# A change to a kernel

A Trainium2 kernel in raw Bass. Each change is traced through the code before it is run; then its result is given, and at the end why.

## The inputs

From the reference program:

~~~python
kernel_name = 'mk_hybrid_d2_jaxref_r8_2926e0'
~~~

The reference program's inputs, by name, type and shape:

~~~text
L0_attn_a_x: float32 [1, 2048, 128]
L0_attn_a_w_qkv: float32 [384, 128]
L0_attn_a_w_out: float32 [128, 128]
L0_attn_a_q_norm_w: float32 [8]
L0_attn_a_k_norm_w: float32 [8]
L0_attn_b_W_qk: float32 [128, 256]
L0_attn_b_b_qk: float32 [256]
L0_attn_b_W_v: float32 [128, 256]
L0_attn_b_b_v: float32 [256]
L0_attn_b_W_g: float32 [128, 256]
L0_attn_b_b_g: float32 [256]
L0_attn_b_W_o: float32 [256, 128]
L0_attn_b_b_o: float32 [128]
L0_ffn_Win: float32 [128, 64]
L0_ffn_bin_: float32 [64]
L0_ffn_W1: float32 [64, 16]
L0_ffn_b1: float32 [64, 16]
L0_ffn_W2: float32 [64, 16]
L0_ffn_b2: float32 [64]
L0_ffn_Wout: float32 [64, 128]
L0_ffn_bout: float32 [128]
L1_attn_a_W_qkv: float32 [384, 128]
L1_attn_a_W_out: float32 [128, 128]
L1_attn_b_time_decay: float32 [128]
L1_attn_b_time_first: float32 [128]
L1_attn_b_time_mix_k: float32 [1, 1, 128]
L1_attn_b_time_mix_v: float32 [1, 1, 128]
L1_attn_b_time_mix_r: float32 [1, 1, 128]
L1_attn_b_Wk: float32 [128, 128]
L1_attn_b_Wv: float32 [128, 128]
L1_attn_b_Wr: float32 [128, 128]
L1_attn_b_Wo: float32 [128, 128]
L1_ffn_ln1_w: float32 [128]
L1_ffn_ln1_b: float32 [128]
L1_ffn_ln2_w: float32 [128]
L1_ffn_ln2_b: float32 [128]
L1_ffn_conv_w: float32 [128, 1, 3]
L1_ffn_attn_w: float32 [128, 384]
L1_ffn_proj_w: float32 [128, 128]
L1_ffn_router_w: float32 [128, 4]
L1_ffn_expert_wv: float32 [4, 128, 1024]
L1_ffn_expert_proj: float32 [4, 512, 128]
~~~

## The kernel

This version passes the check below. Parts that the changes do not touch are left out, as marked.

~~~python
# ... lines 1 to 3 stand in the diff
from contextlib import ExitStack
F32 = mybir.dt.float32
BF16 = mybir.dt.bfloat16
F32R = mybir.dt.float32r
I32 = mybir.dt.int32
ACT = mybir.ActivationFunctionType
ALU = mybir.AluOpType
AX = mybir.AxisListType
T, C, H = 2048, 128, 16
P = 128
NT = T // P
D = C // H
BANK = 512
QC = BANK // P
NQ = T // BANK
NEG = -1e30
PARTS = 2
KROWS = PARTS * PARTS * D
HROWS = 64
SHIFT = 2
VD = 16
HG = 4
NG = H // HG
PAIRS = HG // 2
GBUFS = 2
M0, INNER = 64, 16
E, DFF = 4, 512
# ... lines 31 to 33 left out
        self.sem, self.sent = sem, 0
    def at(self, n):
        return n + self.sent if self.sent else n
    def done(self, n):
        self.sent += n
class Kernel:
    def __init__(self, nc, ctx):
        self.nc, self.ctx, self.counters, self.count = nc, ctx, {}, 0
    def counter(self, name):
        if name not in self.counters:
            self.counters[name] = Counter(self.ctx.enter_context(self.nc.semaphore(name)))
        return self.counters[name]
    def sb(self, name, shape, dtype=F32, ctx=None):
        self.count += 1
        return (ctx or self.ctx).enter_context(self.nc.sbuf_tensor(f"{name}_{self.count}", shape, dtype))
    def ps(self, name, shape, ctx, dtype=F32):
        self.count += 1
        return ctx.enter_context(self.nc.psum_tensor(f"{name}_{self.count}", shape, dtype))
class Chain:
    def __init__(self, eng, counter):
        self.eng, self.counter, self.n = eng, counter, 0
    def __call__(self, ins):
        self.n += 1
        ins.then_inc(self.counter.sem, 1)
        self.eng.wait_ge(self.counter.sem, self.counter.at(self.n))
def bcast(ap, axis, n):
    a = ap.unsqueeze(axis)
    shape = list(a.shape)
    shape[axis] = n
    return a.broadcast_to(shape)
def rounded(ap):
    return ap.bitcast(F32R)
def head_rows(h):
    return slice(HROWS * (h % 2), HROWS * (h % 2) + HROWS)
def load_k(eng, tile, k_dram, g, cols, sig):
    rows = k_dram.rearrange("(g p i d) a t -> g i (d a) p t", p=PAIRS, i=2, d=D)
# ... lines 70 to 74 left out
    rows = q_dram.rearrange("a (g p i d) c t -> a g i (d c) p t", p=PAIRS, i=2, d=D)
# ... lines 76 to 89 left out
def store_queries(eng, parts_dram, c, copy, parts, sig):
    eng.dma_start(parts_dram[0][:, :, copy, c * BANK:(c + 1) * BANK].rearrange("a p t -> p a t"), parts[:, 0]).then_inc(sig.sem, 16)
# ... lines 92 to 96 left out
def load_stage(k, d, w):
    nc = k.nc
    with ExitStack() as ctx:
        maskf = k.sb("mask_f32", [P, P], F32, ctx)
        tp = k.ps("weight_t", [P, BANK], ctx)
        loaded, turned, kept = k.counter("loaded"), k.counter("weights_turned"), k.counter("weights_kept")
# ... lines 103 to 134 left out
                nc.vector.memset(w["mask_row"][:, 0:BANK - P], 0.0).then_inc(kept.sem, 1)
                nc.vector.tensor_copy(w["mask_row"][:, BANK - P:BANK], maskf[:]).then_inc(kept.sem, 1)
# ... lines 137 to 181 left out
    for half in range(2):
        at = slice(half * M0, half * M0 + M0)
# ... lines 184 to 218 left out
    def done(self):
        self.read.done(NQ)
        self.ready.done(NQ)
# ... lines 222 to 225 left out
        ins = k.nc.scalar.activation(out[:, i, :], src[:, i, :], ACT.Identity, bias=w["ln_shift"][:, 0, i:i + 1], scale=w["ln_rstd"][:, 0, i:i + 1])
    ins.then_inc(k.counter("first_norm").sem, 1)
class Norm:
    def __init__(self, k, w, src, dst, dst_t, banks, ctx, affine=None, order=tuple(range(NQ)), known=True, twice=False, conv=None, eps=1e-5):
        self.k, self.nc, self.w, self.src, self.dst, self.dst_t = k, k.nc, w, src, dst, dst_t
# ... lines 231 to 233 left out
        self.std, self.rstd, self.shift = (w["ln_" + n][:, 0:self.N] for n in ("std", "rstd", "shift"))
        self.step, self.var_ready, self.std_ready, self.scale_ready = (k.counter("ln_" + n) for n in ("step", "var", "std", "scale"))
        self.dve_rows, self.act_rows, self.turned, self.kept = (k.counter("ln_" + n) for n in ("dve_rows", "act_rows", "turned", "kept"))
# ... lines 237 to 240 left out
        chain = Chain(dve, self.step)
# ... lines 242 to 248 left out
        ins = nc.vector.tensor_scalar(std[:, 0], mv[:, :, 1], self.eps, None, ALU.add)
# ... lines 250 to 264 left out
        self.steps = chain.n
# ... lines 266 to 288 left out
        nc, at, cw = self.nc, q * BANK, self.w["conv_w"]
        chain = Chain(dve, self.conv_step)
        chain.n = 2 * q
# ... lines 292 to 307 left out
            ins = self.nc.tensor.transpose(self.banks[n][:, i * P:(i + 1) * P], self.dst[:, QC * q + i, :], self.w["ident"][:])
# ... lines 309 to 317 left out
    def done(self):
        self.step.done(self.steps)
        for sig in (self.var_ready, self.std_ready, self.scale_ready):
            sig.done(1)
        for sig in (self.dve_rows, self.act_rows, self.turned, self.kept):
            sig.done(NQ)
        if self.conv is not None:
            self.conv_step.done(2 * NQ)
            self.convolved.done(NQ)
# ... lines 327 to 330 left out
        turned, kept = k.counter("turned"), k.counter("turn_kept")
        units = [(src, dst, q) for src, dst in jobs for q in range(src.shape[1] // QC)]
# ... lines 333 to 348 left out
def output_stage(k, w, pairs, x, turns=(), norm=None):
    nc = k.nc
    with ExitStack() as ctx:
# ... lines 352 to 354 left out
        turned, kept = k.counter("turned"), k.counter("turn_kept")
        ready, used = k.counter("projected"), k.counter("project_kept")
        stats = RowStats(k, w, x)
        NP = len(pairs)
        units = [(pairs[m][0][:, QC * q:QC * q + QC, :], src_t[m][:, q * BANK:(q + 1) * BANK]) for q in range(NQ) for m in range(NP)]
# ... lines 360 to 369 left out
                        ins = nc.tensor.transpose(tp[:, n % 4, i * P:(i + 1) * P], units[n][0][:, i, :], w["ident"][:])
# ... lines 371 to 411 left out
def linear_project_stage(k, w, wgt, kk, v9, q_t, k_t, norm):
# ... lines 413 to 416 left out
    with ExitStack() as ctx:
        low = k.sb("elu_exp", [P, 2, BANK], F32, ctx)
# ... lines 419 to 424 left out
        turned, kept = k.counter("turned"), k.counter("turn_kept")
# ... lines 426 to 450 left out
                            ins = nc.tensor.transpose(tp[:, 2 * (c % 2) + s, i * P:(i + 1) * P], src[:, QC * c + i, :], w["ident"][:])
# ... lines 452 to 505 left out
def qkv_stage(k, w, jobs, qkv, parts_dram, mode, turned_sb, norm, loads=(), rows=None):
    nc = k.nc
    half = D // 2
    BANKS = 4
    units = [(job, i) for i in range(NT) for job in jobs]
    NU = len(jobs) * QC
    normed = mode == "norm"
    biased = jobs[0][2] is not None
    with ExitStack() as ctx:
# ... lines 515 to 522 left out
        ready, turned = k.counter("qk_ready"), k.counter("qk_turned")
        cut = [k.counter(f"part{a}_cut") for a in range(PARTS)]
# ... lines 525 to 527 left out
        step = k.counter("qk_step")
        stored = parts_stored(k)
        COPIES = PARTS if rows else 1
        NS = 16 * (COPIES + 1)
# ... lines 532 to 538 left out
        counts = []
# ... lines 540 to 547 left out
        with nc.Block() as block:
            @block.tensor
            def _(pe):
                def project(c):
                    norm.wait(pe, c)
                    for n in range(NU * c, NU * c + NU):
# ... lines 554 to 556 left out
                        width = chunks[0][1].shape[-1]
# ... lines 558 to 571 left out
                            ins = nc.tensor.matmul(tp[c % 2][:, s, i * P:(i + 1) * P], qkv[:, QC * c + i, s * C:(s + 1) * C], w["ident"][:],
                                                   start=False, stop=True, skip_group_check=True)
                    ins.then_inc(turned.sem, 1)
                def take_out(c, a):
                    pe.wait_ge(cut[a].sem, cut[a].at(c + 1))
                    for s in range(2):
                        if c == NQ - 1 and s == 1:
                            pe.wait_ge(keys_cut.sem, keys_cut.at(a + 1))
                        ins = nc.tensor.matmul(tp[c % 2][:, s, :], rounded(w["minus"][:]), rounded(parts[c][:, s, a, :]), start=False, stop=True, skip_group_check=True)
                    ins.then_inc(taken[a].sem, 1)
# ... lines 582 to 591 left out
            def _(act):
# ... lines 593 to 614 left out
                def part(c, a):
# ... lines 616 to 637 left out
            def _(dve):
# ... lines 639 to 660 left out
                def normalise(c):
# ... lines 662 to 664 left out
                    nc.vector.tensor_tensor(x, x, bcast(rms[:, c], 3, D), ALU.mult).then_inc(ready.sem, 1)
                def prepare(c):
                    if biased:
                        for u in range(NU * c, NU * c + NU):
                            (_, dst, bias), i = units[u]
                            dve.wait_ge(projected.sem, projected.at(u + 1))
                            nc.vector.tensor_tensor(dst[:, i, :], out[u % BANKS][:, 0:dst.shape[-1]], bias, ALU.add).then_inc(evacuated.sem, 1)
                    if normed:
                        mean_square(c)
                    dve.wait_ge(evacuated.sem, evacuated.at(NU * c + NU))
# ... lines 675 to 688 left out
                def keys_part(a):
                    if a == 0:
                        dve.wait_ge(turned.sem, turned.at(NQ))
                    else:
                        dve.wait_ge(taken[a - 1].sem, taken[a - 1].at(NQ))
                    nc.vector.tensor_copy(rounded(parts[NQ - 1][:, 1, a, :]), tp[(NQ - 1) % 2][:, 1]).then_inc(keys_cut.sem, 1)
# ... lines 695 to 707 left out
                counts.append(chain.n)
            @block.gpsimd
            def _(pool):
                with nc.allow_non_contiguous_dma(reason="per-channel vectors"):
                    for dst, src in loads:
                        pool.dma_start(dst, src).then_inc(loaded.sem, 16)
            @block.sync
            def _(sp):
                if rows:
                    pad_rows(sp, w, *rows, padded)
                for c in range(NQ - 1 if rows else NQ):
                    sp.wait_ge(cut[PARTS - 1].sem, cut[PARTS - 1].at(c + 1))
                    for copy in range(COPIES):
                        store_q(sp, c, copy)
                    if c < NQ - 1:
                        store_k(sp, c)
                    if rows and c == 1:
                        sp.wait_ge(stored[0].sem, stored[0].at(NS))
                        load_k(sp, rows[1], parts_dram[1], 0, slice(0, BANK), begun)
                        load_q(sp, rows[0], parts_dram[0], 0, slice(0, BANK), begun)
                for c in range(NQ - 1):
                    sp.wait_ge(stored[c].sem, stored[c].at(NS))
# ... lines 730 to 732 left out
        projected.done(len(units))
        evacuated.done(len(units))
        for sig in (ready, turned, *cut, *taken):
            sig.done(NQ)
        keys_cut.done(PARTS)
        for sig in stored:
            sig.done(NS)
        step.done(counts[0])
        norm.done()
        if normed:
            weighted.done(1)
            for sig in (squared, ms_ready, rms_ready):
# ... lines 745 to 790 stand in the diff
    with ExitStack() as ctx:
        uq, uk = ([first_rows[n], k.sb(f"group_{what}", [P, PAIRS, T], F32, ctx)] for n, what in enumerate("qk"))
# ... lines 793 to 802 stand in the diff
        sc = [k.ps(f"score{n}", [P, 2, BANK], ctx) for n in range(2)]
        acc = k.ps("pv", [P, BANK], ctx)
        loaded, begun = [k.counter(f"group_loaded{b}") for b in range(GBUFS)], [k.counter(f"block{c}_rows_loaded") for c in range(2)]
        cleared = [k.counter(f"shift_rows_cleared{b}") for b in range(GBUFS)]
        stored = parts_stored(k)
# ... lines 808 to 846 stand in the diff
                load_q(sp, uq[0], parts_dram[0], 0, slice(BANK, 2 * BANK), begun[1])
                for copy in range(PARTS - 1):
                    store_queries(sp, parts_dram, NQ - 1, copy, last_parts, stored[NQ - 1])
                load_shift(0)
                wait_parts(sp, stored)
                load_k(sp, uk[0], parts_dram[1], 0, OTHER_COLS, loaded[0])
# ... lines 853 to 859 stand in the diff
                        load_shift(what)
                    else:
# ... lines 862 to 875 stand in the diff
                nc.scalar.copy(v9[:, :, :, 0:D], v[:, :, 2 * C:3 * C].rearrange("p t (h d) -> p t h d", d=D)).then_inc(v_ready.sem, 1)
# ... lines 877 to 928 stand in the diff
                                pe.wait_ge(loaded[g % GBUFS].sem, loaded[g % GBUFS].at(loads_of(g)))
                            if u == 0:
                                pe.wait_ge(padded[0].sem, padded[0].at(NPADS * 16))
                            if g >= GBUFS:
# ... lines 933 to 965 stand in the diff
                        pe.wait_ge(out_copied.sem, out_copied.at(u))
                    for h in range(HG):
# ... lines 968 to 1042 stand in the diff
            sig.done(NPADS * 16)
        for b in range(GBUFS):
            loaded[b].done(loads_of(NG - GBUFS + b))
        for b in range(GBUFS):
# ... lines 1047 to 1060 stand in the diff
        if first_norm:
            k.counter("first_norm").done(NQ)
def spline_ffn_stage(k, w, xn_t, x, norm, copies=()):
    nc = k.nc
    HALF = T // 2
    ORDER = (0, 2, 1, 3)
    SLOTS = 8
    with ExitStack() as ctx:
        s2 = k.sb("spline_in", [P, 2, BANK], F32, ctx)
        knot = k.sb("spline_knot", [P, SLOTS, BANK], F32, ctx)
        g = k.sb("spline_sum", [P, 2, 2, 2, BANK], F32, ctx)
# ... lines 1072 to 1079 left out
        with nc.Block() as block:
            @block.tensor
            def _(pe):
                def feed(c):
                    for half in range(2):
                        norm.turn(pe, 2 * c + half)
                    for half in range(2):
                        norm.wait(pe, 2 * c + half)
                        ins = nc.tensor.matmul(sp_in[half * M0:half * M0 + M0, c, :], w["Win"][:],
                                               xn_t[:, half * HALF + c * BANK:half * HALF + (c + 1) * BANK], start=True, stop=True,
                                               tile_position=(0, half * M0))
                    ins.then_inc(fed.sem, 1)
                def project(c):
                    pe.wait_ge(whole.sem, whole.at(c + 1))
                    for half in range(2):
                        at = slice(half * M0, half * M0 + M0)
                        for i in range(QC):
                            ins = nc.tensor.matmul(out[:, 2 * half + c, i * P:(i + 1) * P], g[at, c, 0, (INNER // 2) % 2, i * P:(i + 1) * P], w["Wout"][at, :],
# ... lines 1098 to 1104 left out
            def _(act):
# ... lines 1106 to 1108 left out
                def bend(c, h):
# ... lines 1110 to 1114 left out
                    nc.scalar.activation(knot[:, n % SLOTS, :], s2[:, c, :], ACT.Relu, bias=w["b1"][:, h:h + 1],
                                         scale=w["W1"][:, h:h + 1]).then_inc(knots.sem, 1)
# ... lines 1117 to 1130 left out
            def _(sp):
                for dst, rows in copies:
                    sp.dma_start(dst.rearrange("(p a) c -> p (a c)", p=P), rows.rearrange("(p a) c -> p (a c)", p=P)).then_inc(copied.sem, 16)
# ... lines 1134 to 1136 left out
            def _(pool):
                norm.wait_read(pool)
                nc.gpsimd.tensor_tensor(x[:], x[:], bcast(w["bout"][:], 1, NT), ALU.add).then_inc(biased.sem, 1)
            @block.vector
            def _(dve):
                def add(c, h):
                    n = c * INNER + h
                    dve.wait_ge(knots.sem, knots.at(n + 1))
                    into = g[:, c, h % 2, (h // 2) % 2, :]
# ... lines 1146 to 1157 left out
                def complete(n):
                    dve.wait_ge(out_ready.sem, out_ready.at(n + 1))
                    q = ORDER[n]
                    part = x[:, QC * q:QC * q + QC, :]
# ... lines 1162 to 1190 left out
def chunk_stage(k, w, kk, v, q_t, k_t, width, keep, out, inner=True):
# ... lines 1192 to 1196 left out
    with ExitStack() as ctx:
# ... lines 1198 to 1203 left out
        if inner:
# ... lines 1205 to 1207 left out
            ot = k.sb("tile_out_turned", [P, BANK], F32, ctx)
            pv_ps = k.ps("tile_pv_ps", [P, BANK], ctx)
            st_ps = [k.ps(f"tile_scores_ps{n}", [P, BANK], ctx) for n in range(NB)]
        staged, masked, s_full = k.counter("tile_staged"), k.counter("tile_masked"), k.counter("tile_scored")
# ... lines 1212 to 1214 left out
        NS = 5 if inner else 1
        staged_k, staged_v = k.counter("tile_staged_k"), k.counter("tile_staged_v")
        with nc.Block() as block:
# ... lines 1218 to 1329 left out
            def _(act):
# ... lines 1331 to 1340 left out
                def take_out(i, par):
                    act.wait_ge(o_ready.sem, o_ready.at(i + 1))
                    nc.scalar.copy(out[:, bass.ds(i, 1), :], o_ps[par][:, 0:VW]).then_inc(o_used.sem, 1)
# ... lines 1344 to 1386 left out
        self.step, self.scaled = k.counter("scale_step"), k.counter("rows_scaled")
# ... lines 1388 to 1391 left out
        chain = Chain(dve, self.step)
# ... lines 1393 to 1398 left out
        self.steps = chain.n
    def done(self):
        self.step.done(self.steps)
        self.scaled.done(NQ)
def retention_heads_stage(k, w, v, parts_dram, part, diag, ret, gate, x):
    nc = k.nc
    LONG = 2 * BANK
    ACTU = [(i, 0, min(i * P, LONG)) for i in range(5, NT)]
    DVEU = []
    for i in range(1, NT):
        at = 0 if i < 5 else LONG
# ... lines 1410 to 1412 left out
    ND = NT // QC
# ... lines 1414 to 1423 left out
        ot = k.sb("own_out_turned", [P, BANK], F32, ctx)
# ... lines 1425 to 1513 left out
                def turn_out(h):
                    pe.wait_ge(o_copied.sem, o_copied.at(h + 1))
                    for j in range(NQ):
                        ins = nc.tensor.transpose(o_ps[:, j * P:(j + 1) * P], ot[:, j * P:(j + 1) * P], w["ident"][:])
                    ins.then_inc(o_turned.sem, 1)
# ... lines 1519 to 1560 left out
                def copy_out(h):
                    act.wait_ge(o_ready.sem, o_ready.at(h + 1))
                    if not isinstance(h, int) or h > 0:
                        act.wait_ge(o_turned.sem, o_turned.at(h))
                    nc.scalar.copy(ot[:], o_ps[:]).then_inc(o_copied.sem, 1)
# ... lines 1566 to 1584 left out
                def take_out(h):
                    dve.wait_ge(o_turned.sem, o_turned.at(h + 1))
                    o = o_ps[:].rearrange("p (t e) -> p t e", e=OW)
                    r = ret[:, :, bass.ds(h * VD, VD)]
                    nc.vector.tensor_tensor(r, o[:, :, 0:VD], r, ALU.add).then_inc(o_used.sem, 1)
                    nc.vector.tensor_copy(diag[:, bass.ds(h, 1), :], o[:, :, VD]).then_inc(o_used.sem, 1)
# ... lines 1591 to 1631 left out
        self.k, self.part, self.diag, self.ret, self.gate = k, part, diag, ret, gate
# ... lines 1633 to 1635 left out
        self.step, self.scaled = k.counter("scale_step"), k.counter("rows_scaled")
# ... lines 1637 to 1644 left out
        chain = Chain(dve, self.step)
# ... lines 1646 to 1662 left out
        self.steps = chain.n
    def done(self):
        self.step.done(self.steps)
        for sig in (self.squared, self.ms_ready, self.std_ready):
            sig.done(1)
        self.scaled.done(NQ)
# ... lines 1669 to 1677 left out
        grow, add, e1, e2, gap, top, low, seed, ln_low, sig, y_t = (
            k.sb(n, [P, T], F32, ctx) for n in ("carry_factor", "new_factor", "past_factor", "own_factor", "own_gap", "wkv_top",
                                                "wkv_low", "low_seed", "low_ln", "receptance", "rwkv_t"))
# ... lines 1681 to 1683 left out
        step, act_step = k.counter("rwkv_step"), k.counter("rwkv_act_step")
# ... lines 1685 to 1689 left out
        counts, act_counts = [], []
# ... lines 1691 to 1755 left out
                    nc.vector.scalar_tensor_tensor(gap[:, before], kp[:, q, :], w["first"][:, 0:1], pmax[:, before], ALU.add, ALU.subtract).then_inc(gap_ready.sem, 1)
# ... lines 1757 to 1771 left out
                def divide(q):
                    before = cols(q)
                    dve.wait_ge(seeded.sem, seeded.at(q + 1))
                    chain(nc.vector.tensor_tensor(low[:, before], low[:, before], seed[:, before], ALU.mult))
                    chain(nc.vector.scalar_tensor_tensor(seed[:, before], low[:, before], 2.0, seed[:, before], ALU.subtract, ALU.mult))
                    dve.wait_ge(sig_ready.sem, sig_ready.at(q + 1))
                    chain(nc.vector.scalar_tensor_tensor(top[:, before], top[:, before], -1.0, seed[:, before], ALU.mult, ALU.mult))
                    nc.vector.tensor_tensor(y_t[:, before], top[:, before], sig[:, before], ALU.mult).then_inc(y_ready.sem, 1)
# ... lines 1780 to 1827 left out
        over = k.sb("tiles_filled", [P, E, NT], F32, ctx)
        place = k.sb("places", [P, E, NT], F32, ctx)
        at = k.sb("place", [P, NT], F32, ctx)
# ... lines 1831 to 1835 left out
        steps = k.sb("tile_numbers", [P, SLOTS], F32, ctx)
        rows = k.sb("sorted_rows", [P, SLOTS, WIDTH + 1], F32, ctx)
# ... lines 1838 to 1840 left out
        outs = k.sb("expert_rows", [P, SLOTS, C], F32, ctx)
# ... lines 1842 to 1852 left out
        routed, step, counted, ranked = k.counter("routed"), k.counter("route_step"), k.counter("experts_counted"), k.counter("experts_ranked")
        slot_ready, owner_ready, added = k.counter("slot_ready"), k.counter("tile_expert_ready"), k.counter("moe_added")
        sorted_out, rows_in = k.counter("rows_sorted"), [k.counter(f"block{b}_rows_loaded") for b in range(NB)]
        turned, kept = k.counter("turned"), k.counter("turn_kept")
        upped, gated, hid_ready, downed, out_ready = (k.counter("expert_" + n) for n in ("up", "gate", "hidden", "down", "out"))
        returned, completed = k.counter("rows_returned"), k.counter("moe_rows")
        counts = []
# ... lines 1860 to 1926 left out
                        ins = nc.tensor.transpose(tp[:, s * P:(s + 1) * P], rows[:, j, 0:C], w["ident"][:])
# ... lines 1928 to 2058 left out
def softmax_layer(k, w, qkv, wo, parts_dram, rows, parts_t, x, turns=(), first_norm=None):
# ... lines 2060 to 2071 left out
        part = k.sb("abs_part", [P, H, NT, 3], F32, ctx)
# ... lines 2073 to 2093 left out
            v9 = k.sb("v9", [P, NT, H * (D + 1)], F32, inner)
# ... lines 2095 to 2124 left out
def build(nc, d, out):
    ctx = ExitStack()
    with ctx:
# ... lines 2128 to 2144 left out
        parts_dram = [nc.dram_tensor("q_parts", (PARTS, C, PARTS, T), F32, kind="Internal").ap(),
                      nc.dram_tensor("k_parts", (C, PARTS, T), F32, kind="Internal").ap()]
# ... lines 2147 to 2210 left out
        key = "x" if name == "L0_attn_a_x" else name
# ... lines 2212 to 2216 left out
~~~

## The check

Each version is built for the chip and then run in the instruction-level simulator with its race detector on. The run must end, and the outputs must be finite and agree with the reference within bounds. A version can fail by a data race, a semaphore race, a deadlock, NaN or inf, wrong values, a read of memory that it has not written, or a refusal by the build. The simulator fills memory that was never written with NaN and refuses most reads of bytes that still belong to an earlier tile.

## Change 1, to the kernel above

~~~diff
--- before.py
+++ after.py
@@ -1,3 +1,4 @@
+import math
 import numpy as np
 import concourse.bass as bass
 from concourse import mybir
@@ -745,46 +746,52 @@
                 sig.done(NQ)
 UNITS = [(g, j if g % 2 == 0 else NQ - 1 - j) for g in range(NG) for j in range(NQ)]
 LOAD_STEPS = 10
+FILLS = 3
+AHEAD = 6
+LEAD = 4
+def step_width(steps, t):
+    u, kt = steps[t]
+    return BANK - max(0, kt - QC * UNITS[u][1]) * P
 def attention_plan():
     steps = [(u, kt) for u, (_, j) in enumerate(UNITS) for kt in range(QC * (j + 1))]
     first = [min(t for t, (v, _) in enumerate(steps) if v == u) for u in range(len(UNITS))]
     last = [max(t for t, (v, _) in enumerate(steps) if v == u) for u in range(len(UNITS))]
     stream, due = [], []
     for u, (_, j) in enumerate(UNITS):
-        maxima = [("max", u, (h, s, c)) for s in range(QC) for c in range(j + 1) for h in range(HG)]
-        late = LATE if u > 1 else 0
-        stream += maxima[:late] if u else maxima
-        if u:
-            stream.append(("shift", u - 1, None))
-            stream += maxima[late:]
-        due.append((len(stream) + (LATE if u else 0) + 1, max(first[u] - 3, min(first[u], 2)) if u else 0))
-    stream.append(("shift", len(UNITS) - 1, None))
+        stream += [(u, s, c, hp) for s in range(QC) for c in range(j + 1) for hp in range(PAIRS)]
+        due.append((len(stream), max(first[u] - LEAD, min(first[u], 2))))
     ends = [last[(g + 1) * NQ - 1] for g in range(NG)]
     free = [ends[g - GBUFS] + LOAD_STEPS if g >= GBUFS else -1 for g, _ in UNITS]
-    ring, at = [], 0
-    for t in range(-1, len(steps)):
-        for half in range(2):
-            for u in range(len(UNITS)):
-                if t == last[u] + 3 and half == 1:
-                    ring.append((t, half, "out", u, None))
-            if t < 0:
-                want = due[0][0] + AHEAD if half else 0
-            else:
-                room = [(min(n, len(stream)) - at, 2 * (d - t) - half) for n, d in due]
-                want = at + max([0] + [-(-n // max(1, left)) for n, left in room if n > 0])
-            while at < min(want, len(stream)) and t >= free[stream[at][1]]:
-                ring.append((t, half) + stream[at])
+    weight = [3 * BANK + 4 * step_width(steps, t) for t in range(len(steps))]
+    fills = {(-1, FILLS - 1): list(range(due[0][0] + AHEAD))}
+    at, goal = due[0][0] + AHEAD, float(due[0][0] + AHEAD)
+    turned = {0: [0]}
+    for t in range(len(steps)):
+        for third in range(FILLS):
+            part = weight[t] / FILLS
+            left = [(n - goal, sum(weight[t:d]) - third * part) for n, d in due]
+            goal = min(float(len(stream)), goal + max([0.0] + [n * part / max(part, over) for n, over in left if n > 0]))
+            while at < math.ceil(goal - 1e-6) and t >= free[stream[at][0]]:
+                fills.setdefault((t, third), []).append(at)
                 at += 1
+    assert at == len(stream)
+    shifts, outs = {}, {}
     for u in range(len(UNITS)):
-        if last[u] + 3 >= len(steps):
-            ring.append((len(steps), 1, "out", u, None))
-    assert at == len(stream)
-    return steps, first, last, ring
-LATE = 3
-AHEAD = 8
+        end = due[u][0] - 1
+        done = [t for (t, _), items in fills.items() if end in items][0]
+        if u:
+            shifts.setdefault(max(done, 0) + 1, []).append(u)
+        outs.setdefault(min(last[u] + 3, len(steps)), []).append(u)
+    slots = [("shift", 0, None)] + [("score", 0, hp) for hp in range(PAIRS)]
+    for t in range(len(steps) + 1):
+        if t + 1 < len(steps):
+            slots += [("score", t + 1, hp) for hp in range(PAIRS)]
+        slots += [("shift", u, None) for u in shifts.get(t, [])]
+        slots += [("out", u, None) for u in outs.get(t, [])]
+    return steps, first, last, stream, fills, slots, shifts, outs
 def attention_stage(k, w, v, parts_dram, first_rows, last_parts, scale, y, first_norm=None):
     nc = k.nc
-    STEPS, FIRST, LAST, RING = attention_plan()
+    STEPS, FIRST, LAST, STREAM, FILL, SLOT, SHIFTS, OUTS = attention_plan()
     NU, NS = len(UNITS), len(STEPS)
     RBANKS, PSLOTS = 3, 6
     counts = []
@@ -793,10 +800,11 @@
         probs = k.sb("probs", [P, PSLOTS, 2, BANK], F32, ctx)
         v9 = k.sb("v_ones", [P, NT, H, D + 1], F32, ctx)
         mpart = k.sb("max_part", [P, 2, HG * QC, NQ], F32, ctx)
-        mx = k.sb("row_max", [P, HG * QC], F32, ctx)
+        mx = k.sb("row_max", [P, 2, HG * QC], F32, ctx)
         mxb = k.sb("row_max_parts", [P, 2, SHIFT * HG * QC], F32, ctx)
         mxt = k.sb("row_max_turned", [SHIFT * HG * QC, 2, P], F32, ctx)
         ot = k.sb("out_turned", [P, BANK], F32, ctx)
+        yt = k.sb("out_rows", [P, 2, BANK], F32, ctx)
         masked = k.sb("masked_scores", [P, 2, BANK], F32, ctx)
         rden = k.sb("inv_denominator", [P, 2, QC, HG], F32, ctx)
         ring = [k.ps(f"stat{n}", [P, BANK], ctx) for n in range(RBANKS)]
@@ -808,39 +816,42 @@
         padded = [k.counter(f"rows_padded{b}") for b in range(GBUFS)]
         shift_in = [k.counter(f"shift_rows_loaded{n}") for n in range(2)]
         stat_full, stat_used = k.counter("stat_bank_full"), k.counter("stat_bank_used")
-        max_step, max_ready = k.counter("max_step"), k.counter("row_max_ready")
-        scored, expd, pv_done = k.counter("scores_ready"), k.counter("probs_ready"), k.counter("pv_done")
-        out_copied, cut = k.counter("pv_copied_out"), k.counter("probs_masked")
+        max_step, max_found, max_ready = k.counter("max_step"), k.counter("row_max_found"), k.counter("row_max_ready")
+        inverted = k.counter("denominators_inverted")
+        slot_full, slot_read, pv_done = k.counter("score_slot_full"), k.counter("score_slot_read"), k.counter("pv_done")
+        out_copied, cut, divided = k.counter("pv_copied_out"), k.counter("probs_masked"), k.counter("out_rows_divided")
         v_cleared, v_ready, acc_cleared = k.counter("v_cleared"), k.counter("v_ready"), k.counter("acc_cleared")
         NL = NROWS * 16
-        OWN = [n for n, item in enumerate(RING) if item[2] == "max" and item[4][2] == UNITS[item[3]][1]]
+        OWN = [2 * n + i for n, (u, s, c, hp) in enumerate(STREAM) if c == UNITS[u][1] for i in range(2)]
         DIAG = [t for t, (u, kt) in enumerate(STEPS) if kt >= QC * UNITS[u][1]]
+        AT = {item: m for m, item in enumerate(SLOT)}
+        BANKS_TO = [2 * (max(n for n, item in enumerate(STREAM) if item[0] == u) + 1) for u in range(NU)]
         def first_col(t):
             u, kt = STEPS[t]
             return max(0, kt - QC * UNITS[u][1]) * P
         def loads_of(g):
             return NL * (g // GBUFS + 1)
+        def read_to(kind, n, hp=None):
+            return slot_read.at(AT[kind, n, hp] + 1)
         def load_shift_rows(eng, u, heads):
             g, j = UNITS[u]
             for h in heads:
                 at = HROWS * (h % 2) + KROWS
                 rows = uq[g % GBUFS][at:at + SHIFT, h // 2, j * BANK:(j + 1) * BANK].rearrange("n (i q) -> n i q", q=P)
                 eng.dma_start(rows, mxt[h * SHIFT * QC:(h + 1) * SHIFT * QC, u % 2, :]).then_inc(shift_in[u % 2].sem, 16)
-        def shift_at(u):
-            return [n for n, item in enumerate(RING) if item[2] == "shift" and item[3] == u][0]
         with nc.Block() as block:
             @block.sync
             def _(sp):
                 def load_group(g):
                     if g >= GBUFS:
-                        sp.wait_ge(scored.sem, scored.at(2 * LAST[(g - GBUFS + 1) * NQ - 1] + 2))
+                        sp.wait_ge(slot_full.sem, slot_full.at(AT["score", LAST[(g - GBUFS + 1) * NQ - 1], 1] + 1))
                         for i in range(2):
                             rows = uq[g % GBUFS][HROWS * i + KROWS:HROWS * i + KROWS + SHIFT].rearrange("r p t -> r (p t)")
                             sp.dma_start(rows, w["pad"][0].partition_broadcast(SHIFT)).then_inc(cleared[g % GBUFS].sem, 16)
                     load_k(sp, uk[g % GBUFS], parts_dram[1], g, ALL_COLS, loaded[g % GBUFS])
                     load_q(sp, uq[g % GBUFS], parts_dram[0], g, ALL_COLS, loaded[g % GBUFS])
                 def load_shift(u):
-                    sp.wait_ge(stat_used.sem, stat_used.at(shift_at(u) + 1))
+                    sp.wait_ge(slot_read.sem, read_to("shift", u))
                     load_shift_rows(sp, u, range(HG // 2 if u == 0 else HG))
                 sp.wait_ge(stored[1].sem, stored[1].at(0))
                 load_k(sp, uk[0], parts_dram[1], 0, slice(BANK, 2 * BANK), begun[1])
@@ -853,7 +864,7 @@
                 load_q(sp, uq[0], parts_dram[0], 0, OTHER_COLS, loaded[0])
                 pad_rows(sp, w, uq[1], uk[1], padded[1])
                 load_group(1)
-                todo = [(item[0], 1, item[3]) for item in RING if item[2] == "shift" and item[3] > 0]
+                todo = [(t, 1, u) for t, units in SHIFTS.items() for u in units]
                 todo += [(LAST[(g - GBUFS + 1) * NQ - 1] + 1, 0, g) for g in range(GBUFS, NG)]
                 for _, is_shift, what in sorted(todo):
                     if is_shift:
@@ -862,14 +873,55 @@
                         load_group(what)
             @block.gpsimd
             def _(pool):
-                nc.gpsimd.memset(v9[:], 1.0).then_inc(v_cleared.sem, 1)
-                for n, t in enumerate(DIAG):
+                chain = Chain(pool, max_step)
+                def mask_probs(t):
                     for hp in range(2):
-                        pool.wait_ge(expd.sem, expd.at(2 * t + hp + 1))
+                        pool.wait_ge(slot_read.sem, read_to("score", t, hp))
                         tile = probs[:, (2 * t + hp) % PSLOTS, :, 0:P]
                         nc.gpsimd.affine_select(tile, tile, [[0, 2], [1, P]], ALU.is_ge, 0.0, base=0, channel_multiplier=-1).then_inc(cut.sem, 1)
+                def cut_max(u):
+                    high, low = (mxb[:, u % 2, :].rearrange("p (h n i) -> p n h i", n=SHIFT, i=QC)[:, n] for n in range(SHIFT))
+                    if u >= 2:
+                        pool.wait_ge(slot_full.sem, slot_full.at(AT["shift", u - 2, None] + 1))
+                    pool.wait_ge(max_found.sem, max_found.at(u + 1))
+                    top = mx[:, u % 2].rearrange("p (h i) -> p h i", i=QC)
+                    chain(nc.gpsimd.tensor_copy(rounded(high), top))
+                    nc.gpsimd.tensor_tensor(rounded(low), top, high, ALU.subtract).then_inc(max_ready.sem, 1)
+                def divide(u):
+                    g, j = UNITS[u]
+                    pool.wait_ge(inverted.sem, inverted.at(u + 1))
+                    o = yt[:, u % 2, :].rearrange("p (t h x) -> p t h x", h=HG, x=32)
+                    dst = y[:, j * QC:(j + 1) * QC, g * HG * D:(g + 1) * HG * D].rearrange("p t (h d) -> p t h d", d=D)
+                    nc.gpsimd.tensor_tensor(dst, o[:, :, :, 0:D], bcast(rden[:, u % 2], 3, D), ALU.mult).then_inc(divided.sem, 1)
+                nc.gpsimd.memset(v9[:], 1.0).then_inc(v_cleared.sem, 1)
+                ended = [max([t for (t, _), items in FILL.items() if max(items) >= BANKS_TO[u] // 2 - 1 and min(items) < BANKS_TO[u] // 2]) for u in range(NU)]
+                todo = [(t, 1, mask_probs, t) for t in DIAG]
+                todo += [(ended[u], 2, cut_max, u) for u in range(NU)]
+                todo += [(t + 3, 0, divide, u) for t, units in OUTS.items() for u in units]
+                for _, _, act_on, what in sorted(todo, key=lambda item: item[:2]):
+                    act_on(what)
+                counts.append(chain.n)
             @block.scalar
             def _(act):
+                def copy_out(u):
+                    act.wait_ge(pv_done.sem, pv_done.at(LAST[u] + 1))
+                    if u >= 1:
+                        act.wait_ge(slot_full.sem, slot_full.at(AT["out", u - 1, None] + 1))
+                    nc.scalar.copy(ot[:], acc[:]).then_inc(out_copied.sem, 1)
+                def exponent(t, hp, m):
+                    n = 2 * t + hp
+                    if n >= PSLOTS:
+                        act.wait_ge(pv_done.sem, pv_done.at((n - PSLOTS) // 2 + 1))
+                    width = BANK - first_col(t)
+                    nc.scalar.activation(probs[:, n % PSLOTS, :, 0:width], sc[m % 2][:, :, 0:width], ACT.Exp, scale=scale).then_inc(slot_read.sem, 1)
+                def take_shift(u, m):
+                    if u >= 2:
+                        act.wait_ge(shift_in[u % 2].sem, shift_in[u % 2].at(HG * 16 * (u // 2)))
+                    nc.scalar.copy(rounded(mxt[:, u % 2, :]), sc[m % 2][0:mxt.shape[0], 0, 0:P]).then_inc(slot_read.sem, 1)
+                def take_out(u, m):
+                    if u >= 2:
+                        act.wait_ge(divided.sem, divided.at(u - 1))
+                    nc.scalar.copy(yt[:, u % 2, :], sc[m % 2][:, 0, :]).then_inc(slot_read.sem, 1)
                 store_keys(act, parts_dram, NQ - 1, last_parts, stored[NQ - 1])
                 store_queries(act, parts_dram, NQ - 1, PARTS - 1, last_parts, stored[NQ - 1])
                 act.wait_ge(v_cleared.sem, v_cleared.at(1))
@@ -877,52 +929,44 @@
                 if first_norm:
                     for c in range(NQ - 1):
                         first_norm(c)
-                act.wait_ge(stat_used.sem, stat_used.at(shift_at(0) + 1))
+                act.wait_ge(slot_full.sem, slot_full.at(1))
+                take_shift(0, 0)
+                act.wait_ge(slot_read.sem, read_to("shift", 0))
                 load_shift_rows(act, 0, range(HG // 2, HG))
                 if first_norm:
                     first_norm(NQ - 1)
-                def copy_out(u):
-                    act.wait_ge(pv_done.sem, pv_done.at(LAST[u] + 1))
-                    if u >= 1:
-                        at = [n for n, item in enumerate(RING) if item[2] == "out" and item[3] == u - 1][0]
-                        act.wait_ge(stat_full.sem, stat_full.at(at + 1))
-                    nc.scalar.copy(ot[:], acc[:]).then_inc(out_copied.sem, 1)
-                for t in range(NS):
-                    for hp in range(2):
-                        n = 2 * t + hp
-                        act.wait_ge(scored.sem, scored.at(n + 1))
-                        if n >= PSLOTS:
-                            act.wait_ge(pv_done.sem, pv_done.at((n - PSLOTS) // 2 + 1))
-                        width = BANK - first_col(t)
-                        nc.scalar.activation(probs[:, n % PSLOTS, :, 0:width], sc[hp][:, :, 0:width], ACT.Exp, scale=scale).then_inc(expd.sem, 1)
-                        if hp == 0 and t - 2 in LAST:
-                            copy_out(LAST.index(t - 2))
-                copy_out(NU - 1)
+                for m, (kind, n, hp) in enumerate(SLOT):
+                    if m == 0:
+                        continue
+                    if kind == "out" and LAST[n] + 2 >= NS:
+                        copy_out(n)
+                    act.wait_ge(slot_full.sem, slot_full.at(m + 1))
+                    if kind == "score":
+                        exponent(n, hp, m)
+                        if hp == 0 and n - 2 in LAST:
+                            copy_out(LAST.index(n - 2))
+                    elif kind == "shift":
+                        take_shift(n, m)
+                    else:
+                        take_out(n, m)
             @block.tensor
             def _(pe):
-                def max_unit(n, u, h, s, c):
+                def max_pair(n):
+                    u, s, c, hp = STREAM[n]
                     g, j = UNITS[u]
                     b, at = g % GBUFS, j * BANK + s * P
-                    own = c == j
-                    width = (s + 1) * P if own else BANK
-                    out = ring[n % RBANKS]
-                    rows = head_rows(h)
-                    last = nc.tensor.matmul(out[:, 0:width], rounded(uq[b][rows, h // 2, at:at + P]), rounded(uk[b][rows, h // 2, c * BANK:c * BANK + width]),
-                                            start=True, stop=True, tile_position=(rows.start, 0))
-                    last.then_inc(stat_full.sem, 1)
-                def shift_unit(n, u):
-                    rows = SHIFT * HG * QC
-                    nc.tensor.transpose(ring[n % RBANKS][0:rows, 0:P], mxb[:, u % 2, :], w["ident"][:]).then_inc(stat_full.sem, 1)
-                def out_unit(n, u):
-                    for i in range(QC):
-                        last = nc.tensor.transpose(ring[n % RBANKS][:, i * P:(i + 1) * P], ot[:, i * P:(i + 1) * P], w["ident"][:])
-                    last.then_inc(stat_full.sem, 1)
-                def fill_ring(t, half):
-                    for n, (at, which, kind, u, arg) in enumerate(RING):
-                        if (at, which) != (t, half):
-                            continue
-                        if kind == "max" and arg == (0, 0, 0):
-                            g = UNITS[u][0]
+                    width = (s + 1) * P if c == j else BANK
+                    for i in range(2):
+                        rows, bank = head_rows(2 * hp + i), 2 * n + i
+                        if bank >= RBANKS:
+                            pe.wait_ge(stat_used.sem, stat_used.at(bank + 1 - RBANKS))
+                        nc.tensor.matmul(ring[bank % RBANKS][:, 0:width], rounded(uq[b][rows, hp, at:at + P]), rounded(uk[b][rows, hp, c * BANK:c * BANK + width]),
+                                         start=True, stop=True, tile_position=(rows.start, 0)).then_inc(stat_full.sem, 1)
+                def fill(t, third):
+                    for n in FILL.get((t, third), []):
+                        u, s, c, hp = STREAM[n]
+                        g = UNITS[u][0]
+                        if (s, c, hp) == (0, 0, 0):
                             if u < 2:
                                 pe.wait_ge(begun[u].sem, begun[u].at(NL))
                             else:
@@ -933,33 +977,40 @@
                                 pe.wait_ge(cleared[g % GBUFS].sem, cleared[g % GBUFS].at(2 * 16 * (g // GBUFS)))
                             elif g == 1:
                                 pe.wait_ge(padded[1].sem, padded[1].at(NPADS * 16))
-                        elif kind == "shift":
-                            pe.wait_ge(max_ready.sem, max_ready.at(u + 1))
-                        elif kind == "out":
-                            pe.wait_ge(out_copied.sem, out_copied.at(u + 1))
-                        if n >= RBANKS:
-                            pe.wait_ge(stat_used.sem, stat_used.at(n + 1 - RBANKS))
-                        if kind == "max":
-                            max_unit(n, u, *arg)
-                        elif kind == "shift":
-                            shift_unit(n, u)
-                        else:
-                            out_unit(n, u)
+                        max_pair(n)
+                def wait_slot(m):
+                    if m >= 2:
+                        pe.wait_ge(slot_read.sem, slot_read.at(m - 1))
+                def turn_shift(u):
+                    m, rows = AT["shift", u, None], SHIFT * HG * QC
+                    pe.wait_ge(max_ready.sem, max_ready.at(u + 1))
+                    wait_slot(m)
+                    nc.tensor.transpose(sc[m % 2][0:rows, 0, 0:P], mxb[:, u % 2, :], w["ident"][:]).then_inc(slot_full.sem, 1)
+                def turn_out(u):
+                    m = AT["out", u, None]
+                    pe.wait_ge(out_copied.sem, out_copied.at(u + 1))
+                    wait_slot(m)
+                    for i in range(QC):
+                        last = nc.tensor.transpose(sc[m % 2][:, 0, i * P:(i + 1) * P], ot[:, i * P:(i + 1) * P], w["ident"][:])
+                    last.then_inc(slot_full.sem, 1)
                 def scores(t, hp):
+                    m = AT["score", t, hp]
                     u, kt = STEPS[t]
                     g, j = UNITS[u]
                     b, f = g % GBUFS, first_col(t)
+                    wait_slot(m)
                     if hp == 0 and t == FIRST[u]:
                         pe.wait_ge(shift_in[u % 2].sem, shift_in[u % 2].at(HG * 16 * (u // 2 + 1)))
                     for i in range(2):
                         rows = head_rows(2 * hp + i)
-                        last = nc.tensor.matmul(sc[hp][:, i, 0:BANK - f], rounded(uk[b][rows, hp, kt * P:(kt + 1) * P]),
+                        last = nc.tensor.matmul(sc[m % 2][:, i, 0:BANK - f], rounded(uk[b][rows, hp, kt * P:(kt + 1) * P]),
                                                 rounded(uq[b][rows, hp, j * BANK + f:(j + 1) * BANK]), start=True, stop=True, tile_position=(rows.start, 0))
-                    last.then_inc(scored.sem, 1)
+                    last.then_inc(slot_full.sem, 1)
                 def pv(t):
                     u, kt = STEPS[t]
                     g, j = UNITS[u]
                     f = first_col(t)
+                    pe.wait_ge(slot_read.sem, read_to("score", t, 1))
                     if t in DIAG:
                         pe.wait_ge(cut.sem, cut.at(2 * DIAG.index(t) + 2))
                     if t == FIRST[u] and u > 0:
@@ -968,75 +1019,63 @@
                         last = nc.tensor.matmul(acc[32 * h:32 * h + D + 1, f:BANK], v9[:, kt, g * HG + h, :], probs[:, (2 * t + h // 2) % PSLOTS, h % 2, 0:BANK - f],
                                                 start=kt == 0, stop=kt == QC * j + QC - 1, tile_position=(0, 32 * h))
                     last.then_inc(pv_done.sem, 1)
-                fill_ring(-1, 0)
-                fill_ring(-1, 1)
+                fill(-1, FILLS - 1)
+                turn_shift(0)
                 for hp in range(2):
                     scores(0, hp)
                 pe.wait_ge(v_ready.sem, v_ready.at(1))
                 pe.wait_ge(acc_cleared.sem, acc_cleared.at(1))
-                for t in range(NS):
-                    pe.wait_ge(expd.sem, expd.at(2 * t + 1))
+                for t in range(NS + 1):
+                    fill(t, 0)
                     if t + 1 < NS:
                         scores(t + 1, 0)
-                    fill_ring(t, 0)
+                    fill(t, 1)
                     if t > 0:
                         pv(t - 1)
-                    pe.wait_ge(expd.sem, expd.at(2 * t + 2))
+                    fill(t, 2)
                     if t + 1 < NS:
                         scores(t + 1, 1)
-                    fill_ring(t, 1)
-                pv(NS - 1)
-                fill_ring(NS, 1)
+                    for u in SHIFTS.get(t, []):
+                        turn_shift(u)
+                    for u in OUTS.get(t, []):
+                        turn_out(u)
             @block.vector
             def _(dve):
-                chain = Chain(dve, max_step)
-                nc.vector.memset(acc[:], 0.0).then_inc(acc_cleared.sem, 1)
-                def step(ins):
-                    chain(ins)
-                    dve.wait_ge(max_step.sem, max_step.at(chain.n))
-                def max_unit(n, u, h, s, c):
-                    j = UNITS[u][1]
-                    col = h * QC + s
-                    into = mpart[:, u % 2, col, c:c + 1]
-                    if c == j:
-                        width = (s + 1) * P
-                        at = OWN.index(n)
-                        if at >= 2:
-                            dve.wait_ge(stat_used.sem, stat_used.at(OWN[at - 2] + 1))
-                        nc.vector.tensor_tensor_reduce(masked[:, at % 2, 0:width], ring[n % RBANKS][:, 0:width], w["mask_row"][:, BANK - width:BANK], 1.0, NEG,
-                                                       ALU.add, ALU.max, accum_out=into).then_inc(stat_used.sem, 1)
-                    else:
-                        nc.vector.reduce_max(into, ring[n % RBANKS][:], AX.X).then_inc(stat_used.sem, 1)
-                    if (h, s, c) == (HG - 1, QC - 1, j):
-                        dve.wait_ge(stat_used.sem, stat_used.at(n + 1))
-                        row_max(u)
                 def row_max(u):
                     j = UNITS[u][1]
-                    high, low = (mxb[:, u % 2, :].rearrange("p (h n i) -> p n h i", n=SHIFT, i=QC)[:, n] for n in range(SHIFT))
-                    top = mx[:].rearrange("p (h i) -> p h i", i=QC)
-                    step(nc.vector.tensor_reduce(mx[:], mpart[:, u % 2, :, 0:j + 1], AX.X, ALU.max))
-                    step(nc.vector.tensor_copy(rounded(high), top))
-                    nc.vector.tensor_tensor(rounded(low), top, high, ALU.subtract).then_inc(max_ready.sem, 1)
-                def shift_unit(n, u):
+                    dve.wait_ge(stat_used.sem, stat_used.at(BANKS_TO[u]))
+                    nc.vector.tensor_reduce(mx[:, u % 2], mpart[:, u % 2, :, 0:j + 1], AX.X, ALU.max).then_inc(max_found.sem, 1)
+                def invert(u):
+                    dve.wait_ge(slot_read.sem, read_to("out", u))
                     if u >= 2:
-                        dve.wait_ge(shift_in[u % 2].sem, shift_in[u % 2].at(HG * 16 * (u // 2)))
-                    rows = mxt.shape[0]
-                    nc.vector.tensor_copy(mxt[:, u % 2, :], ring[n % RBANKS][0:rows, 0:P]).then_inc(stat_used.sem, 1)
-                def out_unit(n, u):
-                    g, j = UNITS[u]
-                    o = ring[n % RBANKS][:].rearrange("p (t h x) -> p t h x", h=HG, x=32)
-                    step(nc.vector.reciprocal(rden[:, u % 2], o[:, :, :, D]))
-                    dst = y[:, j * QC:(j + 1) * QC, g * HG * D:(g + 1) * HG * D].rearrange("p t (h d) -> p t h d", d=D)
-                    nc.vector.tensor_tensor(dst, o[:, :, :, 0:D], bcast(rden[:, u % 2], 3, D), ALU.mult).then_inc(stat_used.sem, 1)
-                for n, (_, _, kind, u, arg) in enumerate(RING):
-                    dve.wait_ge(stat_full.sem, stat_full.at(n + 1))
-                    if kind == "max":
-                        max_unit(n, u, *arg)
-                    elif kind == "shift":
-                        shift_unit(n, u)
-                    else:
-                        out_unit(n, u)
-                counts.append(chain.n)
+                        dve.wait_ge(divided.sem, divided.at(u - 1))
+                    o = yt[:, u % 2, :].rearrange("p (t h x) -> p t h x", h=HG, x=32)
+                    nc.vector.reciprocal(rden[:, u % 2], o[:, :, :, D]).then_inc(inverted.sem, 1)
+                nc.vector.memset(acc[:], 0.0).then_inc(acc_cleared.sem, 1)
+                ahead_of = {u: min([n for (at, _), items in FILL.items() for n in items if at >= t + 3] + [len(STREAM)]) for t, units in OUTS.items() for u in units}
+                for n, (u, s, c, hp) in enumerate(STREAM):
+                    for done in range(NU):
+                        if ahead_of[done] == n:
+                            invert(done)
+                    if u >= 2 and (s, c, hp) == (0, 0, 0):
+                        dve.wait_ge(max_ready.sem, max_ready.at(u - 1))
+                    for i in range(2):
+                        bank, col = 2 * n + i, (2 * hp + i) * QC + s
+                        into = mpart[:, u % 2, col, c:c + 1]
+                        dve.wait_ge(stat_full.sem, stat_full.at(bank + 1))
+                        if c == UNITS[u][1]:
+                            width, at = (s + 1) * P, OWN.index(bank)
+                            if at >= 2:
+                                dve.wait_ge(stat_used.sem, stat_used.at(OWN[at - 2] + 1))
+                            nc.vector.tensor_tensor_reduce(masked[:, at % 2, 0:width], ring[bank % RBANKS][:, 0:width], w["mask_row"][:, BANK - width:BANK], 1.0, NEG,
+                                                           ALU.add, ALU.max, accum_out=into).then_inc(stat_used.sem, 1)
+                        else:
+                            nc.vector.reduce_max(into, ring[bank % RBANKS][:], AX.X).then_inc(stat_used.sem, 1)
+                    if 2 * n + 2 == BANKS_TO[u]:
+                        row_max(u)
+                for u in range(NU):
+                    if ahead_of[u] == len(STREAM):
+                        invert(u)
         for sig in begun:
             sig.done(NL)
         for sig in padded:
@@ -1047,14 +1086,17 @@
             cleared[b].done(2 * 16 * (NG // GBUFS - 1))
         for sig in shift_in:
             sig.done(HG * 16 * NU // 2)
-        stat_full.done(len(RING))
-        stat_used.done(len(RING))
+        stat_full.done(2 * len(STREAM))
+        stat_used.done(2 * len(STREAM))
         max_step.done(counts[0])
+        max_found.done(NU)
         max_ready.done(NU)
-        scored.done(2 * NS)
-        expd.done(2 * NS)
+        inverted.done(NU)
+        slot_full.done(len(SLOT))
+        slot_read.done(len(SLOT))
         pv_done.done(NS)
         out_copied.done(NU)
+        divided.done(NU)
         cut.done(2 * len(DIAG))
         for sig in (v_cleared, v_ready, acc_cleared):
             sig.done(1)
~~~

### Trace

1. Hunks in diff order.
- The import adds `math`.
- The plan now yields STREAM (pairs of maxima), FILL (step and third), SLOT, SHIFTS and OUTS. LATE goes and AHEAD becomes 6.
- Buffers: `mx` gains a parity and `yt` [P, 2, BANK] is new.
- Counters: `max_found`, `inverted`, `slot_full`, `slot_read` and `divided` replace `scored` and `expd`.
- SP: the waits of `load_group` and `load_shift` move to slot counters.
- Pool: it gains `cut_max` and `divide` beside the masks.
- ACT: it reads every slot of `sc[m % 2]`.
- PE: `max_pair` uses the three `ring` banks, while scores, shift turns and out turns use `sc[m % 2]`.
- DVE: it keeps the maxima, `row_max` and `invert`.
- The `done` totals follow.

2. Do the plan's numbers hold? Units have j = 0,1,2,3,3,2,1,0, repeated, so there are 160 steps. Each unit has 8(j+1) pairs, 320 in all. Cumulative dues are 8, 24, 48, 80, 112, ... at d = 0, 2, 8, 20, 36, ... The first fill takes pairs 0..13. For u=1, ten pairs remain for t = 0 and 1. In the last third before a due, `over` equals `part`, so `goal` lands on n, and `ceil(goal - 1e-6)` absorbs rounding. The last due is 156-4 = 152, so `assert at == len(stream)` holds.

3. Can a group be filled before it is loaded? `free` is 39+10 = 49 for group 2 and 79+10 = 89 for group 3. After t=36 the demand is about 2 pairs a step from 112. Pair 160 (u=8) then comes near t=60 and pair 240 (u=12) near t=100. Both lie past `free`, so no batch piles up there.

4. Does the slot order match on PE and ACT? SLOT starts shift 0, score(0,0), score(0,1), then per t: score(t+1,0), score(t+1,1), shifts, outs. PE emits `turn_shift(0)`, both `scores(0, hp)`, then the same order in each t, with fills and pv between. ACT walks SLOT itself. At t = 160 there is no score, only out 15 after pv(159). The indices agree to the end.

5. Is `sc` reused safely? For m=2, `pe.wait_ge(slot_read.sem, slot_read.at(m - 1))` asks for 1, the read of slot 0. For any m it asks for the read of m-2, and only ACT increments `slot_read`, on each reading instruction. PE is therefore never in a bank pair that ACT is reading. The two score matmuls use row tiles 0 and 64 but write banks i=0 and i=1, so the different-row-tile hazard of the Trainium skill's PSUM page is avoided. Ring, acc and sc still make 3+1+4 = 8 banks.

6. Ring banks: bank 3 reuses bank 0 and waits `stat_used.at(1)`. Bank 639 waits for 637. DVE increments in bank order and waits `stat_full.at(bank + 1)`. Adjacent banks differ, and the next matmul into a ring bank, from the other row tile, comes only after its `stat_used` wait. This closes.

7. Is a row maximum overwritten early? `row_max(0)` waits for 16 reads and writes `mx[:, 0]`. Pool's `cut_max(0)` waits `max_found.at(1)`. At u=2, DVE waits `max_ready.at(1)` before it touches `mpart[:, 0]`. That increment sits on Pool's subtract, behind the chained copy, so both reads of `mx[:, 0]` have ended. `mxb[:, 0]` is rewritten for u=2 only after `slot_full` passes shift 0. `mxt` is rewritten after `shift_in[0]` reaches 64, when all four row loads of u=0 are in. u=2 cannot add to that semaphore earlier, so each wait has one set of increments.

8. Do the shift rows arrive before the scores? For u=1, pairs end at t ≤ 1, `turn_shift(1)` is at t=2, and `scores(4, 0)` is issued at t=3. For u=4, the pairs end by 35, the turn is by 36, and first use is at step 39. SP takes `(40, 0, 2)` after every shift with t ≤ 39, and its wait is met by scores(39,1), issued at step 38. SP cannot close a cycle here. Group 0's maxima ended by 36, so the reload does not overwrite operands still needed.

9. Could Pool block PE? pv(t-1) needs the mask of t-1. Pool takes divide (key t,0), mask (t,1), cut_max (t,2). At the end of u=1, ended = 1: masks 0 and 1 come first, needing only scores issued at steps up to 0, then `cut_max(1)` serves the turn at step 2. Generally mask(e) needs `exponent(e,1)`, which needs pv(e-3), plus a copy_out that needs pv(e-2) at worst. Both are issued by step e-1. No cycle appears.

10. Could `invert` and `divide` lock? Unit 0 ends at 3, out at 6, divide key 9. DVE inverts before the first pair whose fill is at t ≥ 9, so it only waits on an out already issued at step 6. `divide(0)` at (9,0) needs just that. For the shortest neighbours, units 7 and 8 (last 79 and 83), outs are at 82 and 86. `take_out(8)` waits for divide(6), key 75+6 = 81, so it is met. The tail u=15 has its out at 160, and `ahead_of` is 320, served by the final loop.

11. The output buffers: `copy_out(u)` follows `exponent(LAST+2, 0)` and waits for pv(LAST), which PE issues at step LAST+1. `ot` is protected by the previous out's `slot_full`. The next unit's pv waits `out_copied.at(u)`. For u=15, `LAST[n] + 2 >= NS` gives 161 ≥ 160 and copies just before its out slot. For u=14, 155+2 = 157 stays in the score path. Each copy happens once. `yt` and `rden` are rewritten after `divided.at(u - 1)`, hence after `divide(u-2)` has read both.

12. Probs: the sixth slot wraps at n=6 and waits `pv_done.at(1)`. pv(t) waits for score(t,1)'s read, and ACT increments in order, so hp 0 is covered. Diagonal steps also wait for `cut`. The removed `expd` waits lose nothing.

13. Are the operands legal? Pool reads only SBUF (`probs`, `mx`, `mxb`, `yt`, `rden`), as the skill requires. ACT reads PSUM and writes SBUF. `yt` is wholly written, because `acc` was zeroed and 512 columns are turned. `rounded` output from Pool is a new placement; the Trainium skill does not say how Pool rounds it. Even if it rounds differently from DVE, low = top - high keeps the sum of the two parts.

14. Numbers at the end: `max_step` is now advanced only by Pool and counted by `counts[0]`; 2*320 bank counts, len(SLOT), NU and NS match the increments. SBUF grows by 4096+64 bytes a partition. The total cannot be formed, as the caller's buffers are left out. Whether LATE is used elsewhere is likewise unseen.

15. No fault was found. The riskiest access is Pool's late read of `mx` and `yt` while DVE and ACT run on, closed by `dve.wait_ge(max_ready.sem, max_ready.at(u - 1))` and `act.wait_ge(divided.sem, divided.at(u - 1))`. What remains is the unseen space total and the rounding placement. The forecast is a pass.

Verdict before the run: it passes the check (chance of passing: 81 in 100).

### Result

The version passed the check. It also gave the right result on a Trainium2 chip.

## Why change 1 passed

A near version deadlocked:

~~~text
DeadlockException: Deadlock detected!
simulate(): machine quiescent with 51 timeline(s) still parked — deadlock:
  core 0 I-1604: parked on SemWait { wait: SyncWait { sync_type: semaphore, id: 149, ant_name: Some("pv_done"), wait_mode: sem_ge_imm, wait_value: Some(80), wait_reg: None }, receive_overhead_ns: 4 }
  core 0 I-3977: parked on SemWait { wait: SyncWait { sync_type: semaphore, id: 151, ant_name: Some("probs_masked"), wait_mode: sem_ge_imm, wait_value: Some(64), wait_reg: None }, receive_overhead_ns: 29 }
[cut]
~~~

From that version to this one:

~~~diff
--- before.py
+++ after.py
@@ -898,5 +898,5 @@
                 todo = [(t, 1, mask_probs, t) for t in DIAG]
                 todo += [(ended[u], 2, cut_max, u) for u in range(NU)]
-                todo += [(t, 3, divide, u) for t, units in OUTS.items() for u in units]
+                todo += [(t + 3, 0, divide, u) for t, units in OUTS.items() for u in units]
                 for _, _, act_on, what in sorted(todo, key=lambda item: item[:2]):
                     act_on(what)
@@ -1053,8 +1053,9 @@
                     nc.vector.reciprocal(rden[:, u % 2], o[:, :, :, D]).then_inc(inverted.sem, 1)
                 nc.vector.memset(acc[:], 0.0).then_inc(acc_cleared.sem, 1)
-                before = {n: u for t, units in OUTS.items() for u in units for n in [min([n for (at, _), items in FILL.items() for n in items if at >= t + 3] + [len(STREAM)])] if n < len(STREAM)}
+                ahead_of = {u: min([n for (at, _), items in FILL.items() for n in items if at >= t + 3] + [len(STREAM)]) for t, units in OUTS.items() for u in units}
                 for n, (u, s, c, hp) in enumerate(STREAM):
-                    if n in before:
-                        invert(before[n])
+                    for done in range(NU):
+                        if ahead_of[done] == n:
+                            invert(done)
                     if u >= 2 and (s, c, hp) == (0, 0, 0):
                         dve.wait_ge(max_ready.sem, max_ready.at(u - 1))
@@ -1074,5 +1075,5 @@
                         row_max(u)
                 for u in range(NU):
-                    if u not in before.values():
+                    if ahead_of[u] == len(STREAM):
                         invert(u)
         for sig in begun:
~~~

The tight place is Pool's one ordered list, where a `divide` ahead of a mask can hold up PE. `invert(u)` stands on DVE before the first pair whose fill has `at >= t + 3`, so DVE must first get every bank filled through step t+2.

The near version sorted `(t, 3, divide, u)`. Unit 6 ends at step 75 with its out at 78, so `divide(6)` preceded the mask of step 79. PE waits for that mask in pv(79), which it issues at step 80 before `fill(80, 2)`. DVE needed that fill's pairs before `invert(6)`, and `divide(6)` waited for `inverted`. That closes the cycle.

The message fits. `probs_masked` 64 is the 32nd diagonal step, step 79. `pv_done` 80 is likely `copy_out(7)`, which waits for `LAST[7] + 1`, behind exponent(81, 0). The Pool and DVE waits are cut from the message, so those two edges come from the code.

`(t + 3, 0, divide, u)` puts `divide(6)` at (81, 0), behind the masks of 79 and 80. PE can then issue all fills through step 80. The mask of 81 is needed only by pv(81), at step 82. The deciding rule comes from the code: an in-order list must not put a wait ahead of work that the wait itself depends on.

The trace in hindsight. The forecast was right. Steps 9 and 10 decided it, by running Pool's keys against PE's step order. Step 10 is incomplete in "so it only waits on an out already issued at step 6": `invert(0)` also stands behind every pair filled through step 8. That dependency is the one that deadlocked the near version; the key (9, 0) covers it, since pv(9) is issued at step 10. Step 15 placed the main risk on buffer reuse of `mx` and `yt`, not on this ordering. The other counts recompute correctly, among them 160 steps, 320 pairs, due 152 and key 81. The run settles the doubts of steps 13 and 14 on Pool's rounded write and on space, which rested on left-out lines or unstated rules; the chip's right result supports the rounding too.

To carry over. When work moves to another engine's fixed list, take each wait there and list everything the awaited engine must do first, including unrelated items ahead of it. Then check that none of it needs an item placed later in the waiting engine's list, above all where a short unit makes the next diagonal steps follow at once.
